# Rotary attention: query-key scores from split float32r operands, with the split shared between the scalar and vector engines

A Trainium2 kernel in raw Bass, reviewed for correctness before it was run.

## The reference

~~~python
import numpy as np
import jax
import jax.numpy as jnp
def _softmax(x, axis=-1):
    return jax.nn.softmax(x, axis=axis)
def _gelu(x):
    return jax.nn.gelu(x, approximate=True)
def _silu(x):
    return jax.nn.silu(x)
def _sigmoid(x):
    return jax.nn.sigmoid(x)
def _layernorm(x, axis=-1, eps=1e-05):
    m = jnp.mean(x, axis=axis, keepdims=True)
    v = jnp.var(x, axis=axis, keepdims=True)
    return (x - m) / jnp.sqrt(v + eps)
def _scatter_add(tgt, idx, src, axis=0):
    return tgt.at[idx].add(src)
def _segment_sum(src, seg, n):
    return jax.ops.segment_sum(src, seg, n)
kernel_name = 'mk_hybrid_d1_jaxref_r8_50ffb7'
def setup_inputs(seed: int=0):
    np.random.seed(seed)
    _w = jnp.asarray
    def _L0_attn_a_setup():
        import jax, jax.numpy as jnp
        import numpy as np
        import math
        NUM_BUCKETS = 32
        MAX_DISTANCE = 128
        HEADS = 16
        D_MODEL = 128
        def _relative_position_bucket(rel_pos, num_buckets=NUM_BUCKETS, max_distance=MAX_DISTANCE):
            n = jnp.maximum(-rel_pos, 0)
            max_exact = num_buckets // 2
            is_small = n < max_exact
            val_large = max_exact + (jnp.log(jnp.maximum(n, 1).astype(jnp.float32) / max_exact) / math.log(max_distance / max_exact) * (num_buckets - max_exact)).astype(jnp.int32)
            val_large = jnp.minimum(val_large, num_buckets - 1)
            return jnp.where(is_small, n, val_large)
        key = jax.random.key(seed)
        ks = jax.random.split(key, 7)
        d = D_MODEL
        s = 1.0 / math.sqrt(d)
        x = jax.random.normal(ks[0], (2, 256, d), dtype=jnp.float32)
        Wq = jax.random.normal(ks[1], (d, d), dtype=jnp.float32) * s
        Wk = jax.random.normal(ks[2], (d, d), dtype=jnp.float32) * s
        Wv = jax.random.normal(ks[3], (d, d), dtype=jnp.float32) * s
        Wo = jax.random.normal(ks[4], (d, d), dtype=jnp.float32) * s
        bo = jnp.zeros((d,), dtype=jnp.float32)
        rel_emb = jax.random.normal(ks[5], (NUM_BUCKETS, HEADS), dtype=jnp.float32) * 0.02
        return {'x': x, 'Wq': Wq, 'Wk': Wk, 'Wv': Wv, 'Wo': Wo, 'bo': bo, 'rel_emb': rel_emb}
    _L0_attn_a_in = _L0_attn_a_setup()
    def _L0_attn_b_setup():
        import jax, jax.numpy as jnp
        import numpy as np
        HEADS = 16
        DIM_HEAD = 64
        ROT_DIM = 32
        SCALE = DIM_HEAD ** (-0.5)
        def _rope(x):
            n = x.shape[2]
            inv_freq = 1.0 / 10000.0 ** (jnp.arange(0, ROT_DIM, 2, dtype=jnp.float32) / ROT_DIM)
            ang = jnp.arange(n, dtype=jnp.float32)[:, None] * inv_freq[None, :]
            cos, sin = (jnp.cos(ang), jnp.sin(ang))
            x_rot, x_pass = (x[..., :ROT_DIM], x[..., ROT_DIM:])
            x1 = x_rot[..., 0::2]
            x2 = x_rot[..., 1::2]
            y1 = x1 * cos - x2 * sin
            y2 = x2 * cos + x1 * sin
            y = jnp.stack([y1, y2], axis=-1).reshape(x_rot.shape)
            return jnp.concatenate([y, x_pass], axis=-1)
        key = jax.random.key(seed)
        ks = jax.random.split(key, 5)
        b, n, d = (4, 256, 128)
        inner = HEADS * DIM_HEAD
        return {'queries': jax.random.normal(ks[0], (b, n, d), jnp.float32), 'Wq': jax.random.normal(ks[1], (d, inner), jnp.float32) * d ** (-0.5), 'Wkv': jax.random.normal(ks[2], (d, 2 * inner), jnp.float32) * d ** (-0.5), 'Wout': jax.random.normal(ks[3], (inner, d), jnp.float32) * inner ** (-0.5), 'bout': jnp.zeros((d,), jnp.float32)}
    _L0_attn_b_in = _L0_attn_b_setup()
    def _L0_ffn_setup():
        import jax, jax.numpy as jnp
        import numpy as np
        B, S, D = (4, 512, 128)
        E, F_EXP = (16, 256)
        F_C = 2.0
        F_SH = 256
        key = jax.random.key(seed)
        ks = jax.random.split(key, 8)
        s = 0.02
        return {'hidden_states': jax.random.normal(ks[0], (B, S, D), jnp.float32), 'gate_w': jax.random.normal(ks[1], (E, D), jnp.float32) * s, 'Wg': jax.random.normal(ks[2], (E, F_EXP, D), jnp.float32) * s, 'Wu': jax.random.normal(ks[3], (E, F_EXP, D), jnp.float32) * s, 'Wd': jax.random.normal(ks[4], (E, D, F_EXP), jnp.float32) * s, 'Ws_g': jax.random.normal(ks[5], (F_SH, D), jnp.float32) * s, 'Ws_u': jax.random.normal(ks[6], (F_SH, D), jnp.float32) * s, 'Ws_d': jax.random.normal(ks[7], (D, F_SH), jnp.float32) * s}
    _L0_ffn_in = _L0_ffn_setup()
    _d = {'L0_attn_a_x': _L0_attn_a_in['x'], 'L0_attn_a_Wq': _L0_attn_a_in['Wq'], 'L0_attn_a_Wk': _L0_attn_a_in['Wk'], 'L0_attn_a_Wv': _L0_attn_a_in['Wv'], 'L0_attn_a_Wo': _L0_attn_a_in['Wo'], 'L0_attn_a_bo': _L0_attn_a_in['bo'], 'L0_attn_a_rel_emb': _L0_attn_a_in['rel_emb'], 'L0_attn_b_Wq': _L0_attn_b_in['Wq'], 'L0_attn_b_Wkv': _L0_attn_b_in['Wkv'], 'L0_attn_b_Wout': _L0_attn_b_in['Wout'], 'L0_attn_b_bout': _L0_attn_b_in['bout'], 'L0_ffn_gate_w': _L0_ffn_in['gate_w'], 'L0_ffn_Wg': _L0_ffn_in['Wg'], 'L0_ffn_Wu': _L0_ffn_in['Wu'], 'L0_ffn_Wd': _L0_ffn_in['Wd'], 'L0_ffn_Ws_g': _L0_ffn_in['Ws_g'], 'L0_ffn_Ws_u': _L0_ffn_in['Ws_u'], 'L0_ffn_Ws_d': _L0_ffn_in['Ws_d']}
    _x0 = _d['L0_attn_a_x']
    _d['L0_attn_a_x'] = jax.random.normal(jax.random.fold_in(jax.random.key(seed), 1), (16, 256, 128), dtype=_x0.dtype)
    del _x0
    return _d
def reference(L0_attn_a_x, L0_attn_a_Wq, L0_attn_a_Wk, L0_attn_a_Wv, L0_attn_a_Wo, L0_attn_a_bo, L0_attn_a_rel_emb, L0_attn_b_Wq, L0_attn_b_Wkv, L0_attn_b_Wout, L0_attn_b_bout, L0_ffn_gate_w, L0_ffn_Wg, L0_ffn_Wu, L0_ffn_Wd, L0_ffn_Ws_g, L0_ffn_Ws_u, L0_ffn_Ws_d):
    def _L0_attn_a_ref(x, Wq, Wk, Wv, Wo, bo, rel_emb):
        import jax, jax.numpy as jnp
        import numpy as np
        import math
        NUM_BUCKETS = 32
        MAX_DISTANCE = 128
        HEADS = 16
        D_MODEL = 128
        def _relative_position_bucket(rel_pos, num_buckets=NUM_BUCKETS, max_distance=MAX_DISTANCE):
            n = jnp.maximum(-rel_pos, 0)
            max_exact = num_buckets // 2
            is_small = n < max_exact
            val_large = max_exact + (jnp.log(jnp.maximum(n, 1).astype(jnp.float32) / max_exact) / math.log(max_distance / max_exact) * (num_buckets - max_exact)).astype(jnp.int32)
            val_large = jnp.minimum(val_large, num_buckets - 1)
            return jnp.where(is_small, n, val_large)
        b, n, d = x.shape
        h = HEADS
        dh = d // h
        scale = dh ** (-0.5)
        q = (x @ Wq).reshape(b, n, h, dh).transpose(0, 2, 1, 3)
        k = (x @ Wk).reshape(b, n, h, dh).transpose(0, 2, 1, 3)
        v = (x @ Wv).reshape(b, n, h, dh).transpose(0, 2, 1, 3)
        sim = jnp.einsum('bhid,bhjd->bhij', q, k) * scale
        pos = jnp.arange(n, dtype=jnp.int32)
        rel_pos = pos[None, :] - pos[:, None]
        buckets = _relative_position_bucket(rel_pos)
        bias = rel_emb[buckets]
        sim = sim + jnp.transpose(bias, (2, 0, 1))[None]
        mask_value = -jnp.finfo(sim.dtype).max
        causal_mask = jnp.triu(jnp.ones((n, n), dtype=bool), k=1)
        sim = jnp.where(causal_mask[None, None], mask_value, sim)
        attn = jax.nn.softmax(sim, axis=-1)
        out = jnp.einsum('bhij,bhjd->bhid', attn, v)
        out = out.transpose(0, 2, 1, 3).reshape(b, n, d)
        return out @ Wo + bo
    def _L0_attn_b_ref(queries, Wq, Wkv, Wout, bout):
        import jax, jax.numpy as jnp
        import numpy as np
        HEADS = 16
        DIM_HEAD = 64
        ROT_DIM = 32
        SCALE = DIM_HEAD ** (-0.5)
        def _rope(x):
            n = x.shape[2]
            inv_freq = 1.0 / 10000.0 ** (jnp.arange(0, ROT_DIM, 2, dtype=jnp.float32) / ROT_DIM)
            ang = jnp.arange(n, dtype=jnp.float32)[:, None] * inv_freq[None, :]
            cos, sin = (jnp.cos(ang), jnp.sin(ang))
            x_rot, x_pass = (x[..., :ROT_DIM], x[..., ROT_DIM:])
            x1 = x_rot[..., 0::2]
            x2 = x_rot[..., 1::2]
            y1 = x1 * cos - x2 * sin
            y2 = x2 * cos + x1 * sin
            y = jnp.stack([y1, y2], axis=-1).reshape(x_rot.shape)
            return jnp.concatenate([y, x_pass], axis=-1)
        b, n, _ = queries.shape
        q = queries @ Wq
        kv = queries @ Wkv
        k, v = jnp.split(kv, 2, axis=-1)
        split_heads = lambda t: t.reshape(b, n, HEADS, DIM_HEAD).transpose(0, 2, 1, 3)
        q, k, v = (split_heads(q), split_heads(k), split_heads(v))
        q, k = (_rope(q), _rope(k))
        sim = jnp.einsum('bhid,bhjd->bhij', q, k) * SCALE
        attn = jax.nn.softmax(sim, axis=-1)
        out = jnp.einsum('bhij,bhjd->bhid', attn, v)
        out = out.transpose(0, 2, 1, 3).reshape(b, n, HEADS * DIM_HEAD)
        return out @ Wout + bout
    def _L0_ffn_ref(hidden_states, gate_w, Wg, Wu, Wd, Ws_g, Ws_u, Ws_d):
        import jax, jax.numpy as jnp
        import numpy as np
        B, S, D = (4, 512, 128)
        E, F_EXP = (16, 256)
        F_C = 2.0
        F_SH = 256
        b, s, d = hidden_states.shape
        e = gate_w.shape[0]
        cap = int(s * F_C / e)
        logits = jnp.einsum('bsd,ed->bse', hidden_states, gate_w)
        scores = jax.nn.softmax(logits, axis=-1).transpose(0, 2, 1)
        topk_w, topk_idx = jax.lax.top_k(scores, cap)
        x_tok = jnp.take_along_axis(hidden_states[:, None, :, :], topk_idx[..., None], axis=2)
        g = jnp.einsum('becd,efd->becf', x_tok, Wg)
        u = jnp.einsum('becd,efd->becf', x_tok, Wu)
        h = jax.nn.gelu(g, approximate=False) * u
        eo = jnp.einsum('becf,edf->becd', h, Wd) * topk_w[..., None]
        offs = (jnp.arange(b) * s)[:, None, None]
        flat_idx = (topk_idx + offs).reshape(-1)
        flat = jnp.zeros((b * s, d), hidden_states.dtype)
        flat = flat.at[flat_idx].add(eo.reshape(-1, d))
        out = flat.reshape(b, s, d)
        gs = jnp.einsum('bsd,fd->bsf', hidden_states, Ws_g)
        us = jnp.einsum('bsd,fd->bsf', hidden_states, Ws_u)
        shared = jnp.einsum('bsf,df->bsd', jax.nn.gelu(gs, approximate=False) * us, Ws_d)
        return out + shared
    x = L0_attn_a_x
    x = x + _L0_attn_a_ref(_layernorm(x, axis=-1), L0_attn_a_Wq, L0_attn_a_Wk, L0_attn_a_Wv, L0_attn_a_Wo, L0_attn_a_bo, L0_attn_a_rel_emb)
    x = x + _L0_ffn_ref(_layernorm(x, axis=-1), L0_ffn_gate_w, L0_ffn_Wg, L0_ffn_Wu, L0_ffn_Wd, L0_ffn_Ws_g, L0_ffn_Ws_u, L0_ffn_Ws_d)
    x = x + _L0_attn_b_ref(_layernorm(x, axis=-1), L0_attn_b_Wq, L0_attn_b_Wkv, L0_attn_b_Wout, L0_attn_b_bout)
    x = x + _L0_ffn_ref(_layernorm(x, axis=-1), L0_ffn_gate_w, L0_ffn_Wg, L0_ffn_Wu, L0_ffn_Wd, L0_ffn_Ws_g, L0_ffn_Ws_u, L0_ffn_Ws_d)
    return x
_drawn_inputs = setup_inputs
def setup_inputs(seed=0):
    import zlib
    import numpy as np
    out = dict(_drawn_inputs(seed))
    spreads = {'L0_attn_a_bo': (0.0, 0.1), 'L0_attn_b_bout': (0.0, 0.1)}
    factors = {'L0_attn_a_rel_emb': 8.0,
     'L0_ffn_gate_w': 8.0,
     'L0_ffn_Wg': 8.0,
     'L0_ffn_Wu': 8.0,
     'L0_ffn_Wd': 8.0,
     'L0_ffn_Ws_g': 3.611,
     'L0_ffn_Ws_u': 3.548,
     'L0_ffn_Ws_d': 3.559}
    for name, (base, spread) in spreads.items():
        noise = np.random.default_rng([zlib.crc32(name.encode()), seed]).standard_normal(out[name].shape)
        drawn = base * np.exp(spread * noise) if base else spread * noise
        out[name] = jnp.asarray(drawn.astype(out[name].dtype))
    for name, factor in factors.items():
        out[name] = (out[name] * factor).astype(out[name].dtype)
    return out
~~~

## The kernel before

This version passed the check below.

Parts that the change does not touch are left out, as marked.

~~~python
import math
from contextlib import ExitStack, contextmanager
import numpy as np
import concourse.bass as bass
from concourse import mybir
F32 = mybir.dt.float32
F32R = mybir.dt.float32r
BF16 = mybir.dt.bfloat16
ALU = mybir.AluOpType
ACT = mybir.ActivationFunctionType
AX = mybir.AxisListType
NB = 16
N = 256
D = 128
NH = 2
NT = NB * NH
EPS = 1e-5
BIG = 1.0e38
@contextmanager
def semaphores(nc, tag, names):
    held = {n: nc.alloc_semaphore(tag + n) for n in names.split()}
    yield held
# ... lines 23 to 58 left out
def causal_attention(nc, ctx, x, ident, x_in, wq, wk, wv, wo, bo, rel_emb, buckets):
    H, DH = 16, 8
    GROUPS, GH = 4, 4
    SCALE = DH ** -0.5
    LT, LP, LN_ = 2, 4, 6
    PARTS = [(0, 0), (0, 1), (0, 2), (1, 0), (1, 1), (2, 0)]
    RUNS = [[(m, 1) for m in range(6)], [(0, 3), (3, 2), (5, 1)]]
    KR = DH * len(PARTS)
    def sb(name, shape, dt=F32):
        return ctx.enter_context(nc.sbuf_tensor("a_" + name, shape, dt))
    def bank(name):
        return ctx.enter_context(nc.psum_tensor("a_" + name, [128, 512], F32))
# ... lines 71 to 92 left out
    parts = nc.dram_tensor("a_parts", (2, 2, H, 3, DH, N), BF16)
    parts_dram = parts.ap()
    SKEW = 8
    scratch = nc.dram_tensor("a_bias_by_distance", (SKEW, H, 384), F32)
    S, PT = [bank("S0"), bank("S1")], [bank("PT0"), bank("PT1")]
    OT, ON, QK, M = bank("OT"), bank("ON"), bank("QK"), bank("M")
# ... lines 99 to 102 left out
    NDMA = 9
    ev_act = lambda h: h % 4 == 3
    N_EV_ACT = 4
    LOOPS = (NB - 2) // 2
# ... lines 107 to 183 left out
    def _(pe):
# ... lines 185 to 234 left out
        TB = (0, 128, 256)
# ... lines 236 to 291 left out
    def _(act):
# ... lines 293 to 315 left out
        def copy_p(b, h):
# ... lines 317 to 319 left out
            else:
                need(act, s["ot"], GROUPS * (b - 1) + (h + 8) // 4 + 1)
            nc.scalar.copy(prob_t[h % 8][:, :], PT[h % 2][:, 0:384]).then_inc(s["pta"], 1)
        def copy_o(b, j):
            act.wait_ge(s["ot"], GROUPS * b + j + 1)
            need(act, s["on"], GROUPS * b + j)
            nc.scalar.copy(o_t[:, :], OT[:, 0:N]).then_inc(s["ots"], 1)
        prep_a(0)
        prep_b(0)
        prep_c(0, 0)
        prep_d(0)
        def iteration(b, par, attend, prep):
            for step in range(H if attend else 12):
# ... lines 333 to 349 left out
                if step == 9 and real(b - 1):
                    act.wait_ge(s["of"], b)
                    nc.scalar.copy(of_t[:, :], M[:, 0:N]).then_inc(s["ofs"], 1)
        stepper(act, iteration)
    @blk.vector
    def _(dve):
        dve.wait_ge(s["w_loaded"], 64)
        nc.vector.tensor_copy(w_hi[:, :, :], w_in[:, 0:3, :]).then_inc(s["w_split"], 1)
        dve.wait_ge(s["w_split"], 1)
        nc.vector.tensor_tensor(w_lo[:, :, :], w_in[:, 0:3, :], w_hi[:, :, :].bitcast(F32), ALU.subtract).then_inc(s["w_split"], 1)
        dve.wait_ge(s["dist_done"], 1)
        nc.vector.tensor_scalar(dist_bias[:, :], M[0:H, 0:384], 1.0 / SCALE, None, ALU.mult).then_inc(s["dist_copied"], 1)
        dve.wait_ge(s["x0_loaded"], 16)
        def prep_a(b):
            chain = Chain(dve, s["prep"], 3, b)
            need(dve, s["xb"], b)
            stats_tiles(nc, dve, chain, x, b, stat, mv, gate).then_inc(s["mv"], 1)
            chain.close()
        def prep_n(b):
            dve.wait_ge(s["rstd"], b + 1)
            need(dve, s["xt"], b)
            norm_tiles(nc, x, b, mv, rstd, xn).then_inc(s["xn_r"], 1)
        def prep_b(b):
            dve.wait_ge(s["xth"], b + 1)
            nc.vector.tensor_tensor(xt_lo[:, :], M[:, 0:N], xt_hi[:, :].bitcast(F32), ALU.subtract).then_inc(s["xtl"], 1)
        def prep_c(b):
            dve.wait_ge(s["q1"], b + 1)
            need(dve, s["q3"], b)
            nc.vector.tensor_tensor(rest[:, :], QK[:, :], part[0][:, :], ALU.subtract).then_inc(s["rs"], 1)
        def copy_and_bias(b, h, cb, ch, attend, copy):
            if attend:
                dve.wait_ge(s["sc"], H * b + h + 1)
                need(dve, s["tr"], H * b + h - 3)
            if copy:
# ... lines 384 to 398 left out
        def normalise(b, j):
            dve.wait_ge(s["on"], GROUPS * b + j + 1)
            turned = ON[:, 0:NH * 128].rearrange("p (t g r) -> p t g r", t=NH, g=GH)
            nc.vector.reciprocal(r_sum[:, :, :], turned[:, :, :, DH]).then_inc(s["norm"], 1)
            dve.wait_ge(s["norm"], GROUPS * b + j + 1)
            if j == 0:
# ... lines 405 to 415 left out
        def iteration(b, par, attend, prep):
            for step in range(H if attend else 12):
# ... lines 418 to 431 left out
                if step == 11 and real(b - 1):
                    dve.wait_ge(s["wo"], b)
                    dve.wait_ge(s["xb"], b)
                    tiles = bass.ds(2 * (b - 1), 2)
                    nc.vector.tensor_tensor(x[:, tiles, :], x[:, tiles, :], M[:, 0:N].rearrange("p (t d) -> p t d", t=NH),
                                            ALU.add).then_inc(s["x_done"], 1)
        stepper(dve, iteration)
def pipelined(eng, iteration, count, depth, lead):
# ... lines 440 to 448 left out
def expert_choice_ffn(nc, tag, x, ident, gate_w, wg, wu, wd, ws_g, ws_u, ws_d, slots):
    E, F, CAP = 16, 256, 32
    FT = F // 128
    EC = E * CAP
    JE = 128 // CAP
    NJ = E // JE
    BG = 128 // E
    NG = NB // BG
    with ExitStack() as ctx:
        def sb(name, shape, dt=F32):
            return ctx.enter_context(nc.sbuf_tensor(tag + name, shape, dt))
# ... lines 460 to 469 left out
        with ExitStack() as mid:
            eo_all = mid.enter_context(nc.sbuf_tensor(tag + "eo_all", [128, NB, NJ, D], F32))
            with ExitStack() as sub:
                xg_hi = sub.enter_context(nc.sbuf_tensor(tag + "xg_hi", [128, E, NB, CAP], F32R))
                xg_lo = sub.enter_context(nc.sbuf_tensor(tag + "xg_lo", [128, E, NB, CAP], F32R))
# ... lines 475 to 480 left out
def normalise_and_share(nc, tag, ctx, x, ident, gate_w, ws_g, ws_u, ws_d, slots, logits, xn_all, slot, E, F, FT, CAP):
    sb = lambda name, shape, dt=F32: ctx.enter_context(nc.sbuf_tensor(tag + name, shape, dt))
    bank = lambda name: ctx.enter_context(nc.psum_tensor(tag + name, [128, 512], F32))
    C = 2 * F + E
# ... lines 485 to 493 left out
    XT, G, U = ([bank(n + str(u)) for u in range(2)] for n in ("XT", "G", "U"))
    L, Y = bank("L"), bank("Y")
# ... lines 496 to 498 left out
    DEPTH, LEAD = 4, 6
    @blk.sync
    def _(sp):
        for src, at in ((ws_g, 0), (ws_u, F), (gate_w, 2 * F)):
            sp.dma_start(w_in[:, at:at + src.shape[1]], src).then_inc(s["w_loaded"], 16)
        sp.dma_start(slot[:, :], slots.rearrange("(a c) -> a c", a=1).broadcast_to([128, CAP])).then_inc(s["d_loaded"], 16)
        sp.dma_start(w_down[:, :, :], ws_d.rearrange("(t p) d -> p t d", p=128)).then_inc(s["d_loaded"], 16)
    @blk.gpsimd
    def _(pool):
        nc.gpsimd.memset(consts[:, 0:1], EPS)
        nc.gpsimd.memset(consts[:, 1:2], -0.5).then_inc(s["ready"], 1)
        pool.wait_ge(s["ready"], 1)
        def iteration(it, par):
            if within(it, NB):
                pool.wait_ge(s["mv"], it + 1)
                need(pool, s["xn"], it - 1)
                rstd_tiles(nc, pool, mv[:, par], consts, rstd[:, par], s["veps"], it + 1).then_inc(s["rstd"], 1)
            b = it - 1
            if within(b, NB):
                pool.wait_ge(s["xn"], b + 1)
                nc.gpsimd.tensor_copy(xn_all[:, bass.ds(2 * b, NH), :], xn[1 - par][:, :, :]).then_inc(s["kept"], 1)
        pipelined(pool, iteration, NB, DEPTH, LEAD)
        pool.wait_ge(s["kept"], NB)
    @blk.vector
    def _(dve):
        dve.wait_ge(s["w_loaded"], 48)
        dve.wait_ge(s["split"], 1)
        nc.vector.tensor_tensor(w_lo[:, :], w_in[:, :], w_hi[:, :].bitcast(F32), ALU.subtract).then_inc(s["split"], 1)
        def iteration(it, par):
            b = it - 2
            if within(b, NB):
                dve.wait_ge(s["xth"], b + 1)
                need(dve, s["lg"], b - 1)
                nc.vector.tensor_tensor(xt_lo[par][:, :], XT[par][:, 0:N], xt_hi[par][:, :].bitcast(F32),
                                        ALU.subtract).then_inc(s["xtl"], 1)
            b = it - 4
            if within(b, NB):
                dve.wait_ge(s["y"], b + 1)
                nc.vector.tensor_tensor(x[:, bass.ds(2 * b, NH), :], x[:, bass.ds(2 * b, NH), :],
                                        Y[:, 0:N].rearrange("p (t d) -> p t d", t=NH), ALU.add).then_inc(s["xadd"], 1)
            b = it - 3
            if within(b, NB):
# ... lines 541 to 545 left out
            if within(b, NB):
                dve.wait_ge(s["rstd"], b + 1)
                need(dve, s["xt"], b - 1)
                need(dve, s["kept"], b - 1)
                norm_tiles(nc, x, b, mv[:, 1 - par], rstd[:, 1 - par], xn[1 - par]).then_inc(s["xn"], 1)
            if within(it, NB):
                chain = Chain(dve, s["prep"], 3, it)
                stats_tiles(nc, dve, chain, x, it, stat, mv[:, par], gate).then_inc(s["mv"], 1)
                chain.close()
        pipelined(dve, iteration, NB, DEPTH, LEAD)
    @blk.scalar
    def _(act):
        act.wait_ge(s["w_loaded"], 48)
        nc.scalar.copy(w_hi[:, :], w_in[:, :]).then_inc(s["split"], 1)
        def iteration(it, par):
            b = it - 1
            if within(b, NB):
                act.wait_ge(s["xt"], b + 1)
                need(act, s["lg"], b - 1)
                nc.scalar.copy(xt_hi[1 - par][:, :], XT[1 - par][:, 0:N]).then_inc(s["xth"], 1)
            b = it - 2
            if within(b, NB):
# ... lines 568 to 576 left out
    def _(pe):
        pe.wait_ge(s["d_loaded"], 32)
        pe.wait_ge(s["split"], 2)
        def iteration(it, par):
            b = it - 1
            if within(b, NB):
                pe.wait_ge(s["xn"], b + 1)
                need(pe, s["xtl"], b - 1)
                for half in range(NH):
                    last = nc.tensor.transpose(XT[1 - par][:, 128 * half:128 * half + 128], xn[1 - par][:, half, :],
                                               ident[:, :])
                last.then_inc(s["xt"], 1)
            b = it - 2
            if within(b, NB):
                pe.wait_ge(s["xtl"], b + 1)
                need(pe, s["hid"], b - 1)
                for bank_, at in ((G[par], 0), (U[par], F)):
# ... lines 594 to 616 left out
def route(nc, tag, ctx, ident, logits, weight, place, E, CAP, BG, NG):
    sb = lambda name, shape, dt=F32: ctx.enter_context(nc.sbuf_tensor(tag + name, shape, dt))
# ... lines 619 to 623 left out
    W = [ctx.enter_context(nc.psum_tensor(tag + f"W{g}", [128, 512], F32)) for g in range(NG)]
    P = [ctx.enter_context(nc.psum_tensor(tag + f"P{g}", [128, 512], F32)) for g in range(NG)]
    s = ctx.enter_context(semaphores(nc, tag, "low exped link weighed turned back"))
    blk = ctx.enter_context(nc.Block())
    flat = lambda t: t[:, :, :, :].rearrange("p t b e -> p (t b) e")
# ... lines 629 to 634 left out
    def _(pe):
        pe.wait_ge(s["weighed"], 1)
        for g in range(NG):
            for half in range(NH):
                tiles = weight[:, half, BG * g:BG * (g + 1), :].rearrange("p b e -> p (b e)")
                last = nc.tensor.transpose(W[g][:, 128 * half:128 * half + 128], tiles, ident[:, :])
            last.then_inc(s["turned"], 1)
        for g in range(NG):
            pe.wait_ge(s["back"], g + 1)
            for half in range(NH):
                last = nc.tensor.transpose(P[g][:, 128 * half:128 * half + 128], ranked[:, g, 128 * half:128 * half + 128],
                                           ident[:, :])
            last.then_inc(s["turned"], 1)
    @blk.vector
    def _(dve):
# ... lines 650 to 654 left out
        link(nc.vector.tensor_reduce(top[:, :], flat(logits), AX.X, ALU.max))
        nc.vector.tensor_tensor(low[:, :, :], flat(logits), over(top[:, :]), ALU.subtract).then_inc(s["low"], 1)
        nc.vector.memset(ones[:, :], 1.0)
        dve.wait_ge(s["exped"], 1)
# ... lines 659 to 661 left out
        for g in range(NG):
            dve.wait_ge(s["turned"], g + 1)
            last = nc.vector.tensor_copy(left[0][:, g, :], W[g][:, 0:N])
        link(last)
# ... lines 666 to 678 left out
        for g in range(NG):
            dve.wait_ge(s["turned"], NG + g + 1)
            for half in range(NH):
                tiles = place[:, half, BG * g:BG * (g + 1), :].rearrange("p b e -> p (b e)")
# ... lines 683 to 687 left out
def gather(nc, tag, ctx, xn_all, place, slot, xg_hi, xg_lo, E, CAP):
    sb = lambda name, shape, dt=F32: ctx.enter_context(nc.sbuf_tensor(tag + name, shape, dt))
    bank = lambda name: ctx.enter_context(nc.psum_tensor(tag + name, [128, 512], F32))
# ... lines 691 to 693 left out
    XH, XL = ([bank(n + str(u)) for u in range(2)] for n in ("XH", "XL"))
    s = ctx.enter_context(semaphores(nc, tag, "hi lo hot got outh outl"))
    blk = ctx.enter_context(nc.Block())
    DEPTH, LEAD = 2, 4
    @blk.gpsimd
    def _(pool):
        def iteration(it, par):
            if within(it, NB):
                pool.wait_ge(s["hi"], it + 1)
                need(pool, s["got"], it - 1)
                nc.gpsimd.tensor_tensor(xs_lo[par][:, :, :], xn_all[:, bass.ds(2 * it, NH), :],
                                        xs_hi[par][:, :, :].bitcast(F32), ALU.subtract).then_inc(s["lo"], 1)
        pipelined(pool, iteration, NB, DEPTH, LEAD)
    @blk.scalar
    def _(act):
        def iteration(it, par):
            if within(it, NB):
                need(act, s["got"], it - 1)
                nc.scalar.copy(xs_hi[par][:, :, :], xn_all[:, bass.ds(2 * it, NH), :]).then_inc(s["hi"], 1)
            b = it - 1
            if within(b, NB):
# ... lines 715 to 746 left out
def experts(nc, tag, ctx, xg_hi, xg_lo, wg, wu, wd, eo_all, E, F, FT, CAP):
    S = NB * CAP
    ST = S // 128
    UNROLL = 4
    sb = lambda name, shape, dt=F32: ctx.enter_context(nc.sbuf_tensor(tag + name, shape, dt))
    bank = lambda name: ctx.enter_context(nc.psum_tensor(tag + name, [128, 512], F32))
# ... lines 753 to 759 left out
    G, U, Y = ([bank(n + str(t)) for t in range(2)] for n in ("G", "U", "Y"))
# ... lines 761 to 806 left out
    def _(act):
        def iteration(e, u, i):
            if within(e, E):
                act.wait_ge(s[f"w_in{u % 2}"], 32 * half_count(e, u, i))
                need(act, s["gu"], FT * (e - 1))
                nc.scalar.copy(w_hi[u % 2][:, :, :], w_in[u % 2][:, :, :]).then_inc(s["w_hi"], 1)
            e, u = e - 1, (u - 1) % UNROLL
            if within(e, E):
# ... lines 815 to 820 left out
    def _(pool):
        def iteration(e, u, i):
            if within(e, E):
                pool.wait_ge(s["w_hi"], e + 1)
                nc.gpsimd.tensor_tensor(w_lo[u % 2][:, :, :], w_in[u % 2][:, :, :], w_hi[u % 2][:, :, :].bitcast(F32),
                                        ALU.subtract).then_inc(s["w_lo"], 1)
        turns(pool, iteration)
    @blk.vector
# ... lines 829 to 873 left out
def combine(nc, tag, ctx, x, ident, place, weight, slot, eo_all, E, CAP, NJ):
    sb = lambda name, shape, dt=F32: ctx.enter_context(nc.sbuf_tensor(tag + name, shape, dt))
    bank = lambda name: ctx.enter_context(nc.psum_tensor(tag + name, [128, 512], F32))
# ... lines 877 to 879 left out
    T = [[bank(f"T{u}{k}") for k in range(2)] for u in range(2)]
    Y = [bank(f"Y{u}") for u in range(2)]
    s = ctx.enter_context(semaphores(nc, tag, "hot mix t0 t1 ta tv y xadd"))
    blk = ctx.enter_context(nc.Block())
    DEPTH, LEAD = 3, 6
    @blk.gpsimd
    def _(pool):
        def iteration(it, par):
            if within(it, NB):
                pool.wait_ge(s["hot"], it + 1)
                need(pool, s["t1"], it - 1)
                w = weight[:, :, bass.ds(it, 1), :].rearrange("p t a e -> p t e a").broadcast_to([128, NH, E, CAP])
                nc.gpsimd.tensor_tensor(mix[par][:, :, :, :], hot[par][:, :, :, :], w, ALU.mult).then_inc(s["mix"], 1)
        pipelined(pool, iteration, NB, DEPTH, LEAD)
    @blk.vector
    def _(dve):
        def iteration(it, par):
# ... lines 897 to 907 left out
            if within(b, NB):
                dve.wait_ge(s["y"], b + 1)
                nc.vector.tensor_tensor(x[:, bass.ds(2 * b, NH), :], x[:, bass.ds(2 * b, NH), :],
                                        Y[par][:, 0:N].rearrange("p (t d) -> p t d", t=NH), ALU.add).then_inc(s["xadd"], 1)
        pipelined(dve, iteration, NB, DEPTH, LEAD)
    @blk.scalar
    def _(act):
        def iteration(it, par):
            b = it - 1
            if within(b, NB):
                act.wait_ge(s["t0"], b + 1)
                need(act, s["y"], b - 1)
                nc.scalar.copy(mix_t[1 - par][:, 0:2, :], T[1 - par][0][:, :].rearrange("p (j s) -> p j s", j=2)).then_inc(s["ta"], 1)
        pipelined(act, iteration, NB, DEPTH, LEAD)
    @blk.tensor
# ... lines 923 to 948 left out
def rotary_attention(nc, ctx, x, ident, wqk, wv, wout, bout, cos, sin):
    H, DH = 16, 64
    PAIRS = H // 2
    W = 2 * N
    LT, LS, LP, LO = 2, 4, 5, 6
    def sb(name, shape, dt=F32):
        return ctx.enter_context(nc.sbuf_tensor("b_" + name, shape, dt))
    def bank(name):
        return ctx.enter_context(nc.psum_tensor("b_" + name, [128, 512], F32))
    CW = 3 * H * DH
    VC = 2 * H * DH
    w_in, w_hi, w_lo = sb("w_in", [128, CW]), sb("w_hi", [128, CW], F32R), sb("w_lo", [128, CW], F32R)
    w_out = sb("w_out", [128, PAIRS, D])
    b_all = sb("b_all", [128, D])
    turn_c, turn_s = sb("turn_c", [128, W]), sb("turn_s", [128, W])
    stat, mv, rstd = sb("stat", [128, NH, 6]), sb("mv", [128, NH, 2]), sb("rstd", [128, 2, NH])
    gate, consts, ones = sb("gate", [128, 1]), sb("consts", [128, 2]), sb("ones", [128, 1, 1, 1])
    xn = sb("xn", [128, NH, D])
    xt_hi, xt_lo = sb("xt_hi", [128, N], F32R), sb("xt_lo", [128, N], F32R)
    swapped = [sb(f"swapped{u}", [128, W]) for u in range(2)]
    scaled = [sb(f"scaled{u}", [128, W]) for u in range(2)]
    turned = sb("turned", [128, W])
    qk = sb("qk", [128, PAIRS, W])
    v = [sb(f"v{u}", [128, NH, H * DH]) for u in range(2)]
    prob = [sb(f"prob{n}", [128, 2, N]) for n in range(4)]
    prob_t = [sb(f"prob_t{n}", [128, 2, N]) for n in range(4)]
    shift, total, r_sum = sb("shift", [128, 4, 2]), sb("total", [128, 4, 2]), sb("r_sum", [128, 4, 2])
    r_wide = [sb(f"r_wide{u}", [128, NH, 2, DH]) for u in range(2)]
    r_t = sb("r_t", [128, N])
    o_t = sb("o_t", [128, PAIRS, N])
    S, PT = [bank("S0"), bank("S1")], [bank("PT0"), bank("PT1")]
    OT, M, QK, VY = bank("OT"), bank("M"), bank("QK"), bank("VY")
    names = ("w_loaded c_loaded hi split ready prep mv veps rstd xn xb xt xth xtl qkp sw tu qk vp vs "
             "sc mx ex tr pt rc rw nt nts ot o y xadd")
    s = ctx.enter_context(semaphores(nc, "b_", names))
    LOOPS = (NB - 2) // 2
    DRAIN = 10
    def stepper(eng, iteration):
        iteration(0, 0, True, True)
        with eng.Fori(0, LOOPS) as i:
            for u in range(2):
                iteration(2 * i + 1 + u, (1 + u) % 2, True, True)
        iteration(NB - 1, (NB - 1) % 2, True, False)
        iteration(NB, NB % 2, False, False)
    def lagged(b, step, lag):
        return (b, step - lag) if step >= lag else (b - 1, step - lag + H)
    def due(b, step, lag, attend):
        n, h = lagged(b, step, lag)
        return (n, h) if (not isinstance(n, int) or n >= 0) and (attend or step < lag) else None
    def projecting(b, step, prep):
        if step in (1, 3):
            return (b, PAIRS - 2 + step // 2) if within(b, NB) else None
        if step % 2 and prep:
            return b + 1, step // 2 - 2
        return None
    X_STEP = 4
    V_STEPS = (6, 8, 10, 12)
    Y_STEP = 5
    blk = ctx.enter_context(nc.Block())
    @blk.sync
    def _(sp):
        sp.dma_start(w_in[:, 0:VC], wqk).then_inc(s["w_loaded"], 16)
        sp.dma_start(w_in[:, VC:CW], wv).then_inc(s["w_loaded"], 16)
        sp.dma_start(turn_c[:, :], cos).then_inc(s["c_loaded"], 16)
        sp.dma_start(turn_s[:, :], sin).then_inc(s["c_loaded"], 16)
        sp.dma_start(w_out[:, :, :], wout.rearrange("(t p) d -> p t d", p=128)).then_inc(s["c_loaded"], 16)
        sp.dma_start(b_all[:, :], bout.rearrange("(a d) -> a d", a=1).broadcast_to([128, D])).then_inc(s["c_loaded"], 16)
    @blk.gpsimd
    def _(pool):
        nc.gpsimd.memset(consts[:, 0:1], EPS)
        nc.gpsimd.memset(consts[:, 1:2], -0.5)
        nc.gpsimd.memset(ones[:, :, :, :], 1.0).then_inc(s["ready"], 1)
        pool.wait_ge(s["ready"], 1)
        pool.wait_ge(s["c_loaded"], 64)
        def prep_r(b):
            pool.wait_ge(s["mv"], b + 1)
            rstd_tiles(nc, pool, mv, consts, rstd, s["veps"], b + 1).then_inc(s["rstd"], 1)
        def prep_x(b):
            pool.wait_ge(s["xn"], b + 1)
            nc.gpsimd.tensor_tensor(x[:, bass.ds(2 * b, 2), :], x[:, bass.ds(2 * b, 2), :],
                                    b_all[:, :].rearrange("p (a d) -> p a d", a=1).broadcast_to([128, NH, D]),
                                    ALU.add).then_inc(s["xb"], 1)
        def rotate(b, p):
            pool.wait_ge(s["sw"], PAIRS * b + p + 1)
            need(pool, s["qk"], PAIRS * b + p)
            nc.gpsimd.tensor_tensor(turned[:, :], swapped[p % 2][:, :], turn_s[:, :], ALU.mult).then_inc(s["tu"], 1)
            pool.wait_ge(s["tu"], PAIRS * b + p + 1)
            need(pool, s["sc"], H * (b - 1) + 2 * p + 2)
            nc.gpsimd.tensor_tensor(qk[:, p, :], scaled[p % 2][:, :], turned[:, :], ALU.add).then_inc(s["qk"], 1)
        def widen(b, h):
            pool.wait_ge(s["rc"], H * b + h + 1)
            need(pool, s["nt"], PAIRS * b + h // 2 - 1)
            two = r_sum[:, h % 4 - 1:h % 4 + 1, :].rearrange("p h (t a) -> p t h a", a=1)
            nc.gpsimd.tensor_tensor(r_wide[(h // 2) % 2][:, :, :, :], two.broadcast_to([128, NH, 2, DH]),
                                    ones[:, :, :, :].broadcast_to([128, NH, 2, DH]), ALU.mult).then_inc(s["rw"], 1)
        prep_r(0)
        prep_x(0)
        for p in range(PAIRS - 2):
            rotate(0, p)
        def iteration(b, par, attend, prep):
            for step in range(H if attend else DRAIN):
                if (nh := due(b, step, LT, attend)) is not None and nh[1] % 2:
                    widen(*nh)
                if (pq := projecting(b, step, prep)) is not None:
# ... lines 1053 to 1059 left out
    def _(pe):
        pe.wait_ge(s["c_loaded"], 64)
        pe.wait_ge(s["split"], 1)
        def transpose_x(b):
            pe.wait_ge(s["xn"], b + 1)
            need(pe, s["sw"], PAIRS * b)
            for half in range(NH):
                last = nc.tensor.transpose(QK[:, 128 * half:128 * half + 128], xn[:, half, :], ident[:, :])
            last.then_inc(s["xt"], 1)
        def project(b, p):
            pe.wait_ge(s["xtl"], b + 1)
            need(pe, s["sw"], PAIRS * b + p)
            for k in range(2):
                out, cols = QK[:, N * k:N * k + N], slice(128 * (2 * p + k), 128 * (2 * p + k) + 128)
                nc.tensor.matmul(out, w_hi[:, cols], xt_hi[:, :], start=True, stop=False)
                nc.tensor.matmul(out, w_hi[:, cols], xt_lo[:, :], start=False, stop=False)
                last = nc.tensor.matmul(out, w_lo[:, cols], xt_hi[:, :], start=False, stop=True)
            last.then_inc(s["qkp"], 1)
        def project_v(b, c):
            pe.wait_ge(s["xtl"], b + 1)
            need(pe, s["vs"], 4 * b + c)
            if c == 0:
                need(pe, s["xadd"], b - 1)
            rows = slice(128 * (c // 2), 128 * (c // 2) + 128)
            cols = slice(VC + 512 * (c % 2), VC + 512 * (c % 2) + 512)
            nc.tensor.matmul(VY[:, :], xt_hi[:, rows], w_hi[:, cols], start=True, stop=False)
            nc.tensor.matmul(VY[:, :], xt_lo[:, rows], w_hi[:, cols], start=False, stop=False)
            nc.tensor.matmul(VY[:, :], xt_hi[:, rows], w_lo[:, cols], start=False, stop=True).then_inc(s["vp"], 1)
        def scores(b, h):
            pe.wait_ge(s["qk"], PAIRS * b + h // 2 + 1)
            need(pe, s["ex"], H * b + h - 1)
            rows = slice(DH * (h % 2), DH * (h % 2) + DH)
            q, k = qk[rows, h // 2, 0:N], qk[rows, h // 2, N:W]
            for t in range(NH):
                last = nc.tensor.matmul(S[h % 2][:, N * t:N * t + N], q[:, 128 * t:128 * t + 128], k[:, :],
                                        start=True, stop=True)
            last.then_inc(s["sc"], 1)
        def transpose_p(b, h):
            pe.wait_ge(s["ex"], H * b + h + 1)
            need(pe, s["pt"], H * b + h - 1)
            for t in range(NH):
                for kt in range(NH):
                    last = nc.tensor.transpose(PT[h % 2][:, N * kt + 128 * t:N * kt + 128 * t + 128],
                                               prob[h % 4][:, t, 128 * kt:128 * kt + 128], ident[:, :])
            last.then_inc(s["tr"], 1)
        def attend_v(b, par, p):
            pe.wait_ge(s["pt"], H * b + 2 * p + 2)
            if p == 0:
                pe.wait_ge(s["vs"], 4 * (b + 1))
            need(pe, s["o"], PAIRS * b + p)
            for kt in range(NH):
# ... lines 1111 to 1122 left out
        def project_out(b):
            pe.wait_ge(s["o"], PAIRS * (b + 1))
            pe.wait_ge(s["vs"], 4 * min(b + 2, NB) if isinstance(b, int) else 4 * (b + 2))
            for half in range(NH):
                for p in range(PAIRS):
# ... lines 1128 to 1155 left out
    def _(act):
        act.wait_ge(s["w_loaded"], 32)
        nc.scalar.copy(w_hi[:, :], w_in[:, :]).then_inc(s["hi"], 1)
        def prep_t(b):
            act.wait_ge(s["xt"], b + 1)
            need(act, s["qkp"], PAIRS * b)
            need(act, s["vp"], 4 * b)
            nc.scalar.copy(xt_hi[:, :], QK[:, 0:N]).then_inc(s["xth"], 1)
        def copy_v(b, par, c):
            act.wait_ge(s["vp"], 4 * b + c + 1)
            need(act, s["ot"], PAIRS * (b - 1))
            nc.scalar.copy(v[par][:, c // 2, 512 * (c % 2):512 * (c % 2) + 512], VY[:, :]).then_inc(s["vs"], 1)
        def exps(b, h):
            act.wait_ge(s["mx"], H * b + h + 1)
            need(act, s["tr"], H * b + h - 3)
            for t in range(NH):
                last = nc.scalar.activation(prob[h % 4][:, t, :], S[h % 2][:, N * t:N * t + N], ACT.Exp,
                                            bias=shift[:, h % 4, t:t + 1], accum_out=total[:, h % 4, t:t + 1])
            last.then_inc(s["ex"], 1)
        def copy_p(b, h):
            act.wait_ge(s["tr"], H * b + h + 1)
            need(act, s["ot"], PAIRS * b + h // 2 - 1)
            nc.scalar.copy(prob_t[h % 4][:, :, :], PT[h % 2][:, :].rearrange("p (k q) -> p k q", k=NH)).then_inc(s["pt"], 1)
        def copy_sums(b, p):
            act.wait_ge(s["nt"], PAIRS * b + p + 1)
            need(act, s["o"], PAIRS * b + p)
            nc.scalar.copy(r_t[:, :], M[:, 0:N]).then_inc(s["nts"], 1)
        prep_t(0)
        for c in range(4):
            copy_v(0, 0, c)
        def iteration(b, par, attend, prep):
            for step in range(H if attend else DRAIN):
                if attend:
                    exps(b, step)
                if step == X_STEP and prep:
                    prep_t(b + 1)
                if (nh := due(b, step, LT, attend)) is not None:
                    copy_p(*nh)
                if (nh := due(b, step, LS, attend)) is not None and nh[1] % 2:
                    copy_sums(nh[0], nh[1] // 2)
                if step in V_STEPS and prep:
                    copy_v(b + 1, 1 - par, V_STEPS.index(step))
        stepper(act, iteration)
    @blk.vector
    def _(dve):
        dve.wait_ge(s["hi"], 1)
        nc.vector.tensor_tensor(w_lo[:, :], w_in[:, :], w_hi[:, :].bitcast(F32), ALU.subtract).then_inc(s["split"], 1)
        dve.wait_ge(s["c_loaded"], 64)
        def prep_a(b):
            chain = Chain(dve, s["prep"], 3, b)
            need(dve, s["xb"], b)
            stats_tiles(nc, dve, chain, x, b, stat, mv, gate).then_inc(s["mv"], 1)
            chain.close()
        def prep_n(b):
            dve.wait_ge(s["rstd"], b + 1)
            need(dve, s["xt"], b)
            norm_tiles(nc, x, b, mv, rstd, xn).then_inc(s["xn"], 1)
        def prep_b(b):
            dve.wait_ge(s["xth"], b + 1)
            nc.vector.tensor_tensor(xt_lo[:, :], QK[:, 0:N], xt_hi[:, :].bitcast(F32), ALU.subtract).then_inc(s["xtl"], 1)
        def rotate(b, p):
            dve.wait_ge(s["qkp"], PAIRS * b + p + 1)
            need(dve, s["qk"], PAIRS * b + p - 1)
            nc.vector.tensor_tensor(scaled[p % 2][:, :], QK[:, :], turn_c[:, :], ALU.mult)
            nc.vector.stream_shuffle(swapped[p % 2][:, :], QK[:, :], [i ^ 1 for i in range(32)]).then_inc(s["sw"], 1)
        def greatest(b, h):
            dve.wait_ge(s["sc"], H * b + h + 1)
            need(dve, s["ex"], H * b + h - 3)
            nc.vector.tensor_reduce(shift[:, h % 4, :], S[h % 2][:, :].rearrange("p (t k) -> p t k", t=NH), AX.X,
                                    ALU.max, negate=True).then_inc(s["mx"], 1)
        def inverse(b, h):
            dve.wait_ge(s["ex"], H * b + h + 1)
            need(dve, s["rw"], PAIRS * b + h // 2 - 1)
            nc.vector.reciprocal(r_sum[:, h % 4, :], total[:, h % 4, :]).then_inc(s["rc"], 1)
        def normalise(b, p):
            dve.wait_ge(s["ot"], PAIRS * b + p + 1)
            dve.wait_ge(s["nts"], PAIRS * b + p + 1)
            if p == 0:
                need(dve, s["y"], b)
            nc.vector.tensor_tensor(o_t[:, p, :], OT[:, 0:N], r_t[:, :], ALU.mult).then_inc(s["o"], 1)
        prep_a(0)
        prep_n(0)
        prep_b(0)
        for p in range(PAIRS - 2):
            rotate(0, p)
        def iteration(b, par, attend, prep):
            for step in range(H if attend else DRAIN):
                if attend:
                    greatest(b, step)
                if step == X_STEP and prep:
                    prep_b(b + 1)
                if (nh := due(b, step, LT, attend)) is not None:
                    inverse(*nh)
                if (nh := due(b, step, LO, attend)) is not None and nh[1] % 2:
                    normalise(nh[0], nh[1] // 2)
                if (pq := projecting(b, step, prep)) is not None:
                    rotate(*pq)
                if step == Y_STEP and not (isinstance(b, int) and b == 0):
                    dve.wait_ge(s["y"], b)
                    dve.wait_ge(s["xb"], b)
                    tiles = bass.ds(2 * (b - 1), 2)
                    nc.vector.tensor_tensor(x[:, tiles, :], x[:, tiles, :], VY[:, 0:N].rearrange("p (t d) -> p t d", t=NH),
                                            ALU.add).then_inc(s["xadd"], 1)
                if prep and step == 0:
                    prep_a(b + 1)
# ... lines 1261 to 1274 left out
def load_constants(nc, x, x_in, ident, ident_in, with_x):
    with nc.semaphore("ident_loaded") as loaded, nc.Block() as blk:
        @blk.sync
        def _(sp):
            sp.dma_start(ident[:, :], ident_in).then_inc(loaded, 16)
            if with_x:
                sp.dma_start(x[:, :, :], x_in.rearrange("b (t p) d -> p (b t) d", p=128)).then_inc(loaded, 16)
            sp.wait_ge(loaded, 32 if with_x else 16)
def store(nc, x, out):
    with nc.semaphore("stored") as stored, nc.Block() as blk:
# ... lines 1285 to 1288 left out
def build(nc, t, out, parts=("a", "f1", "b", "f2")):
    with ExitStack() as top:
        x = top.enter_context(nc.sbuf_tensor("tokens", [128, NT, D], F32))
        ident = top.enter_context(nc.sbuf_tensor("identity", [128, 128], F32))
# ... lines 1293 to 1329 left out
def kernel(**inputs):
# ... lines 1331 to 1334 left out
    tensors = {n: nc.dram_tensor(n, a.shape, mybir.dt.from_np(a.dtype), kind="ExternalInput").ap()
               for n, a in arrays.items()}
    out = nc.dram_tensor("out", (NB, N, D), F32, kind="ExternalOutput").ap()
# ... lines 1338 to 1340 left out
~~~

## The change

The score matmuls of the rotary attention move from plain fp32 operands to float32r, using three products per tile: high by high, high by low, and low by high. The pool engine now adds each rotated pair into a two-deep buffer `qk`. The scalar engine rounds it into `qk_hi`, and the vector engine subtracts to get `qk_lo`. Two new semaphores, `qh` and `ql`, pass each pair down this chain, and `splitting` places the split one odd step behind the rotation.

~~~diff
--- before.py
+++ after.py
@@ -967,9 +967,10 @@
     xt_hi, xt_lo = sb("xt_hi", [128, N], F32R), sb("xt_lo", [128, N], F32R)
     swapped = [sb(f"swapped{u}", [128, W]) for u in range(2)]
     scaled = [sb(f"scaled{u}", [128, W]) for u in range(2)]
     turned = sb("turned", [128, W])
-    qk = sb("qk", [128, PAIRS, W])
+    qk = [sb(f"qk{u}", [128, W]) for u in range(2)]
+    qk_hi, qk_lo = sb("qk_hi", [128, PAIRS, W], F32R), sb("qk_lo", [128, PAIRS, W], F32R)
     v = [sb(f"v{u}", [128, NH, H * DH]) for u in range(2)]
     prob = [sb(f"prob{n}", [128, 2, N]) for n in range(4)]
     prob_t = [sb(f"prob_t{n}", [128, 2, N]) for n in range(4)]
     shift, total, r_sum = sb("shift", [128, 4, 2]), sb("total", [128, 4, 2]), sb("r_sum", [128, 4, 2])
@@ -977,9 +978,9 @@
     r_t = sb("r_t", [128, N])
     o_t = sb("o_t", [128, PAIRS, N])
     S, PT = [bank("S0"), bank("S1")], [bank("PT0"), bank("PT1")]
     OT, M, QK, VY = bank("OT"), bank("M"), bank("QK"), bank("VY")
-    names = ("w_loaded c_loaded hi split ready prep mv veps rstd xn xb xt xth xtl qkp sw tu qk vp vs "
+    names = ("w_loaded c_loaded hi split ready prep mv veps rstd xn xb xt xth xtl qkp sw tu qk qh ql vp vs "
              "sc mx ex tr pt rc rw nt nts ot o y xadd")
     s = ctx.enter_context(semaphores(nc, "b_", names))
     LOOPS = (NB - 2) // 2
     DRAIN = 10
@@ -999,8 +1000,14 @@
         if step in (1, 3):
             return (b, PAIRS - 2 + step // 2) if within(b, NB) else None
         if step % 2 and prep:
             return b + 1, step // 2 - 2
+        return None
+    def splitting(b, step, prep):
+        if step in (1, 3, 5):
+            return (b, PAIRS - 3 + step // 2) if within(b, NB) else None
+        if step % 2 and prep:
+            return b + 1, step // 2 - 3
         return None
     X_STEP = 4
     V_STEPS = (6, 8, 10, 12)
     Y_STEP = 5
@@ -1032,10 +1039,10 @@
             pool.wait_ge(s["sw"], PAIRS * b + p + 1)
             need(pool, s["qk"], PAIRS * b + p)
             nc.gpsimd.tensor_tensor(turned[:, :], swapped[p % 2][:, :], turn_s[:, :], ALU.mult).then_inc(s["tu"], 1)
             pool.wait_ge(s["tu"], PAIRS * b + p + 1)
-            need(pool, s["sc"], H * (b - 1) + 2 * p + 2)
-            nc.gpsimd.tensor_tensor(qk[:, p, :], scaled[p % 2][:, :], turned[:, :], ALU.add).then_inc(s["qk"], 1)
+            need(pool, s["ql"], PAIRS * b + p - 1)
+            nc.gpsimd.tensor_tensor(qk[p % 2][:, :], scaled[p % 2][:, :], turned[:, :], ALU.add).then_inc(s["qk"], 1)
         def widen(b, h):
             pool.wait_ge(s["rc"], H * b + h + 1)
             need(pool, s["nt"], PAIRS * b + h // 2 - 1)
             two = r_sum[:, h % 4 - 1:h % 4 + 1, :].rearrange("p h (t a) -> p t h a", a=1)
@@ -1085,15 +1092,16 @@
             nc.tensor.matmul(VY[:, :], xt_hi[:, rows], w_hi[:, cols], start=True, stop=False)
             nc.tensor.matmul(VY[:, :], xt_lo[:, rows], w_hi[:, cols], start=False, stop=False)
             nc.tensor.matmul(VY[:, :], xt_hi[:, rows], w_lo[:, cols], start=False, stop=True).then_inc(s["vp"], 1)
         def scores(b, h):
-            pe.wait_ge(s["qk"], PAIRS * b + h // 2 + 1)
+            pe.wait_ge(s["ql"], PAIRS * b + h // 2 + 1)
             need(pe, s["ex"], H * b + h - 1)
             rows = slice(DH * (h % 2), DH * (h % 2) + DH)
-            q, k = qk[rows, h // 2, 0:N], qk[rows, h // 2, N:W]
             for t in range(NH):
-                last = nc.tensor.matmul(S[h % 2][:, N * t:N * t + N], q[:, 128 * t:128 * t + 128], k[:, :],
-                                        start=True, stop=True)
+                out, q, k = S[h % 2][:, N * t:N * t + N], slice(128 * t, 128 * t + 128), slice(N, W)
+                nc.tensor.matmul(out, qk_hi[rows, h // 2, q], qk_hi[rows, h // 2, k], start=True, stop=False)
+                nc.tensor.matmul(out, qk_hi[rows, h // 2, q], qk_lo[rows, h // 2, k], start=False, stop=False)
+                last = nc.tensor.matmul(out, qk_lo[rows, h // 2, q], qk_hi[rows, h // 2, k], start=False, stop=True)
             last.then_inc(s["sc"], 1)
         def transpose_p(b, h):
             pe.wait_ge(s["ex"], H * b + h + 1)
             need(pe, s["pt"], H * b + h - 1)
@@ -1179,9 +1187,15 @@
         def copy_sums(b, p):
             act.wait_ge(s["nt"], PAIRS * b + p + 1)
             need(act, s["o"], PAIRS * b + p)
             nc.scalar.copy(r_t[:, :], M[:, 0:N]).then_inc(s["nts"], 1)
+        def split_hi(b, p):
+            act.wait_ge(s["qk"], PAIRS * b + p + 1)
+            need(act, s["sc"], H * (b - 1) + 2 * p + 2)
+            nc.scalar.copy(qk_hi[:, p, :], qk[p % 2][:, :]).then_inc(s["qh"], 1)
         prep_t(0)
+        for p in range(PAIRS - 3):
+            split_hi(0, p)
         for c in range(4):
             copy_v(0, 0, c)
         def iteration(b, par, attend, prep):
             for step in range(H if attend else DRAIN):
@@ -1192,8 +1206,10 @@
                 if (nh := due(b, step, LT, attend)) is not None:
                     copy_p(*nh)
                 if (nh := due(b, step, LS, attend)) is not None and nh[1] % 2:
                     copy_sums(nh[0], nh[1] // 2)
+                if (pq := splitting(b, step, prep)) is not None:
+                    split_hi(*pq)
                 if step in V_STEPS and prep:
                     copy_v(b + 1, 1 - par, V_STEPS.index(step))
         stepper(act, iteration)
     @blk.vector
@@ -1217,8 +1233,12 @@
             dve.wait_ge(s["qkp"], PAIRS * b + p + 1)
             need(dve, s["qk"], PAIRS * b + p - 1)
             nc.vector.tensor_tensor(scaled[p % 2][:, :], QK[:, :], turn_c[:, :], ALU.mult)
             nc.vector.stream_shuffle(swapped[p % 2][:, :], QK[:, :], [i ^ 1 for i in range(32)]).then_inc(s["sw"], 1)
+        def split_lo(b, p):
+            dve.wait_ge(s["qh"], PAIRS * b + p + 1)
+            nc.vector.tensor_tensor(qk_lo[:, p, :], qk[p % 2][:, :], qk_hi[:, p, :].bitcast(F32),
+                                    ALU.subtract).then_inc(s["ql"], 1)
         def greatest(b, h):
             dve.wait_ge(s["sc"], H * b + h + 1)
             need(dve, s["ex"], H * b + h - 3)
             nc.vector.tensor_reduce(shift[:, h % 4, :], S[h % 2][:, :].rearrange("p (t k) -> p t k", t=NH), AX.X,
@@ -1237,8 +1257,10 @@
         prep_n(0)
         prep_b(0)
         for p in range(PAIRS - 2):
             rotate(0, p)
+            if p:
+                split_lo(0, p - 1)
         def iteration(b, par, attend, prep):
             for step in range(H if attend else DRAIN):
                 if attend:
                     greatest(b, step)
~~~

## The check

The check is the build for the chip, then a run in the instruction-level simulator with its race detector on. The run must end, and the outputs must be finite and agree with the reference within bounds. The ways it can end:

A. it passes
B. a data race: two accesses to the same memory (SBUF, PSUM or DRAM) that nothing orders, a PSUM bank conflict among them
C. a semaphore race: a wait that different increments can meet, or an increment or clear that is not ordered with a wait and can change what the wait sees
D. deadlock or hang: instructions wait on each other for ever, whether the build finds the cycle, the simulator stops, or the run times out
E. NaN or inf turns up in an output or on the way
F. wrong values: finite, but they differ from the reference by more than the check allows
G. a read of memory that was never written or still holds another tile's data, or an access out of bounds
H. the build refuses the kernel: no space, an operand or instruction that the hardware rules do not allow, or a check of the builder such as low-precision accumulation
I. the chip stops the program with an error

## The review, before the run

The area of highest risk is the new chain from `qk` through `qh` to `ql`, so every call that feeds it was counted.

**Counts on `qh` and `ql`.**
- Scalar engine: the preamble runs `split_hi(0, p)` for p = 0..4. Its iteration calls `split_hi(*pq)` from `splitting`: pairs 5, 6, 7 of b at steps 1, 3, 5, then pairs 0..4 of b+1 at steps 7..15. That is eight pairs per batch.
- Vector engine: the preamble runs `if p: split_lo(0, p - 1)` inside `for p in range(PAIRS - 2)`, which gives pairs 0..4 and leaves `ql` = 5.
- The vector `iteration` still contains `rotate(*pq)` under `projecting`. No hunk adds a `splitting` branch or any `split_lo` call to it. The lines left out are unchanged, and `split_lo` did not exist before. Nothing else increments `ql`, so 5 is its final value.

**Waits on `ql`.**
- Pool `rotate(0, 6)` at step 1 needs `ql` >= 5 and passes.
- Pool `rotate(0, 7)` at step 3 runs `need(pool, s["ql"], PAIRS * b + p - 1)`, which is 6. Pool stops there with `qk` at 7.
- Scalar `split_hi(0, 5)` and `split_hi(0, 6)` pass at steps 1 and 3, needing `qk` >= 6 and 7. `split_hi(0, 7)` at step 5 needs `qk` >= 8 and stops, after `exps(0, 5)`.
- Vector `rotate(1, 1)` at step 7 needs `qk` >= 8, and `inverse(0, 6)` at step 8 needs `ex` >= 7. The vector engine stops.
- Tensor `scores(0, 10)` would need `ql` >= 6, and the missing `ex` increments stop the engine before that.

No engine can move another, so the run stalls in batch 0, before the `Fori` loop of `stepper` is reached. The place that deserves least trust is the vector engine's `iteration`.

**Could something else fail first?**
- `qk[p % 2]` reuse: the writer for p waits for `ql` >= p-1, so `split_lo(p-2)` is done. That instruction waited on `qh`, so `split_hi(p-2)` is done as well. Ordered.
- `qk_hi` reuse: `need(act, s["sc"], H * (b - 1) + 2 * p + 2)` covers both heads of the pair in the previous batch. `qk_lo` inherits this through `qh`. Ordered.
- `scaled` and `swapped`: the vector engine's `need(dve, s["qk"], PAIRS * b + p - 1)` is unchanged and still covers the pool reads.
- PSUM: in each S bank the group for t=0 closes before the group for t=1 starts. The Trainium skill's PSUM page says that a start clears written-bits and leaves the data, so the finished half survives. The readers' waits on `sc` and the `ex` guard are unchanged.
- Space: `qk_hi` and `qk_lo` take 16 KiB each and the two `qk` buffers 4 KiB. That is about 20 KiB more than before, for roughly 153 KiB per partition in this phase. The Trainium skill's SBUF page gives about 208 KiB usable.
- Operands: float32r tiles written by a scalar copy and a vector subtract, with `.bitcast(F32)` on the high part, repeat the pattern of `xt_hi` and `xt_lo`. The 64-row slices start at partitions 0 and 64, as before.
- Preamble: `split_lo(0, p - 1)` follows `rotate(0, p)`, and pool needs only `ql` >= p-1, so there is no cycle among those calls. `split_hi` now precedes `copy_v` on the scalar engine, which is safe if the hidden tensor preamble projects all six pairs first. The other order would also end in a stall.
- Numerics: dropping low by low is the same approximation as in the projections. The run does not get that far.

Chances: A 2%, B 2%, C 1%, D 92%, E 0%, F 1%, G 1%, H 1%, I 0%.

Forecast: D

## The result

The version deadlocked.

~~~text
DeadlockException: Deadlock detected!
simulate(): machine quiescent with 8 timeline(s) still parked — deadlock:
  core 0 I-5082: parked on SemWait { wait: SyncWait { sync_type: semaphore, id: 120, ant_name: Some("b_ql"), wait_mode: sem_ge_imm, wait_value: Some(6), wait_reg: None }, receive_overhead_ns: 35 }
  core 0 I-5084: parked on DeviceAcquire { device: Engine { engine: Pool, component: WAIT_STAGE }, role: OTHER, parts: DeviceParts { mask: 65535, mode: 0 } }
  core 0 I-5086: parked on DeviceAcquire { device: Engine { engine: Pool, component: WAIT_STAGE }, role: OTHER, parts: DeviceParts { mask: 65535, mode: 0 } }
  core 0 I-5674: parked on SemWait { wait: SyncWait { sync_type: semaphore, id: 129, ant_name: Some("b_rw"), wait_mode: sem_ge_imm, wait_value: Some(2), wait_reg: None }, receive_overhead_ns: 12 }
  core 0 I-7337: parked on SemWait { wait: SyncWait { sync_type: semaphore, id: 118, ant_name: Some("b_qk"), wait_mode: sem_ge_imm, wait_value: Some(8), wait_reg: None }, receive_overhead_ns: 8 }
  core 0 I-7339: parked on DeviceAcquire { device: Engine { engine: Activation, component: WAIT_STAGE }, role: OTHER, parts: DeviceParts { mask: 65535, mode: 0 } }
  core 0 I-8253: parked on SemWait { wait: SyncWait { sync_type: semaphore, id: 115, ant_name: Some("b_qkp"), wait_mode: sem_ge_imm, wait_value: Some(10), wait_reg: None }, receive_overhead_ns: 11 }
  core 0 I-9055: parked on SemWait { wait: SyncWait { sync_type: semaphore, id: 97, ant_name: Some("barrier_Pool_Activation_PE_DVE_SP_release"), wait_mode: sem_ge_imm, wait_value: Some(1), wait_reg: None }, receive_overhead_ns: 0 }
  The program has branches, so an instruction said to be still to come may never run.
  Core 0: PL is stuck at I-5082 (TensorTensor, kernel.py:1044): b_ql (Sem120) is 5 and must be >= 6. Everything found on this core that adds to it has run; DVE I-8189 (TensorTensor, kernel.py:1239) is the last in program order.
  Core 0: SP is stuck at I-9055 (EventSemaphore, just after kernel.py:1022): barrier_Pool_Activation_PE_DVE_SP_release (Sem97) is 0 and must be >= 1. PL I-9058 (EventSemaphore, just before kernel.py:23) would add 4, but comes 207 instructions after I-5082, where PL is stuck; 12 more instructions would add to it.
  Core 0: ACT is stuck at I-7337 (TensorCopy, kernel.py:1194): b_qk (Sem118) is 7 and must be >= 8. PL I-5082 (TensorTensor, kernel.py:1044) would add 1, but PL is stuck at it; 24 more instructions would add to it.
[cut]
~~~

## The repair

A later version passed the same check. Against the failing version:

~~~diff
--- before.py
+++ after.py
@@ -1266,18 +1266,20 @@
                     greatest(b, step)
                 if step == X_STEP and prep:
                     prep_b(b + 1)
                 if (nh := due(b, step, LT, attend)) is not None:
                     inverse(*nh)
                 if (nh := due(b, step, LO, attend)) is not None and nh[1] % 2:
                     normalise(nh[0], nh[1] // 2)
                 if (pq := projecting(b, step, prep)) is not None:
                     rotate(*pq)
+                if (pq := splitting(b, step, prep)) is not None:
+                    split_lo(*pq)
                 if step == Y_STEP and not (isinstance(b, int) and b == 0):
                     dve.wait_ge(s["y"], b)
                     dve.wait_ge(s["xb"], b)
                     tiles = bass.ds(2 * (b - 1), 2)
                     nc.vector.tensor_tensor(x[:, tiles, :], x[:, tiles, :], VY[:, 0:N].rearrange("p (t d) -> p t d", t=NH),
                                             ALU.add).then_inc(s["xadd"], 1)
                 if prep and step == 0:
                     prep_a(b + 1)
                 if prep and step == 2:
~~~

## Why

The change makes `ql` a counter that two waits depend on, pool's `rotate` and the tensor engine's `scores`, but only part of its producer was written. `split_lo` is the only thing that increments it. Its only call is `split_lo(0, p - 1)` in the vector engine's preamble, under `if p:` inside `for p in range(PAIRS - 2)`. That covers pairs 0 to 4, so `ql` ends at 5. The scalar engine received both halves, a preamble loop and a `splitting` branch in its `iteration`. The vector engine's `iteration` still had `rotate(*pq)` and no `split_lo` call after it.

**Waiter and producer in code order.** Pool's preamble rotates pairs 0 to 5 of batch 0, and `projecting` adds pair 6 at step 1 and pair 7 at step 3. The new line `need(pool, s["ql"], PAIRS * b + p - 1)` asks for 5 at pair 6 and for 6 at pair 7. The sixth increment should come from a `split_lo(0, 5)` at vector step 1, and that call does not exist. The tool says so: `b_ql (Sem120) is 5 and must be >= 6. Everything found on this core that adds to it has run`. The root is therefore a wait with no remaining producer. The other engines queue up behind it.

**The other parked engines.**
- Scalar: `split_hi(0, 7)` at step 5 waits for `qk` >= 8. Pool stopped with 7, as the message `b_qk (Sem118) is 7 and must be >= 8` shows.
- The wait on `b_rw` >= 2: pool's second `widen` is `widen(0, 3)` at its step 5, after the stuck `rotate(0, 7)` of step 3. By elimination the waiter is the tensor engine, but its line is among those left out.
- The wait on `b_qkp` >= 10: this is the first line of the vector engine's `rotate(1, 1)` at step 7, since 8 + 1 + 1 = 10. The tensor engine supplies `qkp`. That it stands at the `rw` wait ahead of `project(1, 1)` is inferred.
- SP waits at the closing barrier, which pool never reaches.

**The repair.** The two added lines, `if (pq := splitting(b, step, prep)) is not None:` and `split_lo(*pq)`, remove the fault. They give the vector engine the same schedule as the scalar engine. The calls now number 5 in the preamble, 3 in each of 16 batches, and 5 more in each of the 15 iterations that prepare a next batch. That is 5 + 48 + 75 = 128, or eight per batch.

For the stuck trip, the scalar engine's `split_hi(0, 5)` at step 1 needs `qk` >= 6, which pool's preamble supplies. `split_lo(0, 5)` follows at vector step 1, and pool's step 3 finds `ql` at 6.

This cures the fault. Without the calls `qk_lo` is never written for pair 5 of batch 0 or any later pair, and `scores` reads it. Removing pool's wait instead would still leave `scores(0, 10)` waiting on `ql` >= 6, and would leave `qk[p % 2]` unprotected (not run).

**Not involved.** The pool wait itself is right and stays: it protects `qk[p % 2]` until both splits of pair p-2 have read it. The three score products, the `sc` guard in `split_hi` and the preamble order are also unchanged in the version that passed.

**Not settled.** The tool text is cut, and it names no engine for the `b_rw` and `b_qkp` waits in the part shown.

## On a chip

It would hang on a chip too, because pool waits for a sixth increment that no instruction in the program issues. The Trainium skill's page on debugging hangs lists unsatisfiable semaphore waits among the causes of kernel-level hangs. The missing call itself rests on the code and the tool's message; no chip run is shown.

## The review in hindsight

The forecast and the cause were both right. The deciding step was to list every `split_lo` call: "No hunk adds a `splitting` branch or any `split_lo` call to it." With `ql` fixed at 5, the first wait above 5 named the stuck call, pool's `rotate(0, 7)`, exactly as the tool reported. The scalar engine's stop at `split_hi(0, 7)` was right as well.

Two secondary steps differ from the dump in detail. "Vector `rotate(1, 1)` at step 7 needs `qk` >= 8" is true and names the right call, and `qk` stays at 7, but that is the call's second wait. The dump shows the engine at the first, `b_qkp` >= 10.

"the missing `ex` increments stop the engine before that" was stated as fact for the tensor engine. The dump instead shows a wait on `b_rw` >= 2, by elimination the tensor engine's. That line is left out above, so the stopping point should have been left open. Neither point affects the verdict.

## What to carry to other kernels

When a change adds a producer-consumer chain to a software-pipelined kernel, count the calls of each stage in the preamble and in the iteration, engine by engine. Where each stage handles every item once, they must come to the same total. A stage that is called only in the preamble can let the first few waits pass, so that the stall appears some steps later. Compare the highest value a semaphore can reach with the waits on it: a wait above that value cannot pass.
